# Gated cross-attention followed by a gated top-2 mixture-of-experts feed-forward block

A Trainium2 kernel in raw Bass, and a series of changes to it. Each change is traced through the code, then its result is given.

The kernel walks 16 tiles of 128 rows (two sequences each) through a software pipeline in which step s works on tiles s + 2 down to s - 4. Steps -2 to 3 and 14 to 19 are unrolled, and steps 4 to 13 run in a loop of two steps per trip. The tensor engine does projections, scores, transposes and expert matmuls into eight PSUM banks. The scalar engine copies and exponentiates, the vector engine normalises, subtracts maxima and gates, and GPSIMD does inverse roots, key masking and router weights. Counting semaphores order the engines, and many hazards are covered by a wait on a later instruction of the same in-order queue.

## The reference

~~~python
import numpy as np
import jax
import jax.numpy as jnp
def _softmax(x, axis=-1):
    return jax.nn.softmax(x, axis=axis)
def _gelu(x):
    return jax.nn.gelu(x, approximate=True)
def _silu(x):
    return jax.nn.silu(x)
def _sigmoid(x):
    return jax.nn.sigmoid(x)
def _layernorm(x, axis=-1, eps=1e-05):
    m = jnp.mean(x, axis=axis, keepdims=True)
    v = jnp.var(x, axis=axis, keepdims=True)
    return (x - m) / jnp.sqrt(v + eps)
def _scatter_add(tgt, idx, src, axis=0):
    return tgt.at[idx].add(src)
def _segment_sum(src, seg, n):
    return jax.ops.segment_sum(src, seg, n)
kernel_name = 'mk_flamingo_gated_d1_seqx_r8_e16fd3'
def setup_inputs(seed: int=0):
    np.random.seed(seed)
    _w = jnp.asarray
    def _rec_inputs():
        import jax
        import jax.numpy as jnp
        _rk = jax.random.key(seed)
        x = -0.0002928 + 1 * jax.random.normal(jax.random.fold_in(_rk, 1), (32, 64, 128), jnp.float32)
        _lenS = 64 - jax.random.randint(jax.random.fold_in(_rk, 7), (32,), 0, max(1, 64 // 4) + 1, jnp.int32)
        _lenS2 = 64 - jax.random.randint(jax.random.fold_in(_rk, 8), (32,), 0, max(1, 64 // 4) + 1, jnp.int32)
        _ctx_1024P = jax.random.normal(jax.random.fold_in(_rk, 11), (32, 16, 128), jnp.float32)
        _ctx_1024c = jax.random.dirichlet(jax.random.fold_in(_rk, 511), 0.3 * jnp.ones((16,), jnp.float32), (32, 64))
        _ctx_1024t = jnp.einsum('bsk,bkd->bsd', _ctx_1024c, _ctx_1024P)
        _ctx_1024t = _ctx_1024t * jax.lax.rsqrt(jnp.mean(jnp.square(_ctx_1024t)) + 1e-12) * 0.953939
        ctx_1024 = 2.81802e-05 + 1.00001 * (_ctx_1024t + 0.3 * jax.random.normal(jax.random.fold_in(_rk, 611), (32, 64, 128), jnp.float32))
        _g = jax.random.normal(jax.random.fold_in(_rk, 9001), (2, 1), jnp.float32)
        _g = jnp.sign(_g) * jnp.maximum(jnp.abs(_g), 1.0) + (_g == 0) * 1.0
        g_xattn = _g[0]
        g_ffn = _g[1]
        return (x, ctx_1024, g_xattn, g_ffn)
    x, ctx_1024, g_xattn, g_ffn = _rec_inputs()
    def _L0_xattn_setup():
        import jax, jax.numpy as jnp
        import numpy as np
        D_MODEL = 128
        N_HEADS = 16
        HEAD_DIM = D_MODEL // N_HEADS
        key = jax.random.key(seed)
        k1, k2, k3, k4, k5, k6 = jax.random.split(key, 6)
        B, T_q, T_kv = (4, 128, 512)
        s = 1.0 / np.sqrt(D_MODEL)
        return {'query': jax.random.normal(k1, (B, T_q, D_MODEL), dtype=jnp.float32), 'kv_source': jax.random.normal(k2, (B, T_kv, D_MODEL), dtype=jnp.float32), 'w_q': jax.random.normal(k3, (D_MODEL, D_MODEL), dtype=jnp.float32) * s, 'w_k': jax.random.normal(k4, (D_MODEL, D_MODEL), dtype=jnp.float32) * s, 'w_v': jax.random.normal(k5, (D_MODEL, D_MODEL), dtype=jnp.float32) * s, 'w_o': jax.random.normal(k6, (D_MODEL, D_MODEL), dtype=jnp.float32) * s}
    _L0_xattn_all = _L0_xattn_setup()
    _L0_xattn_in = {k: v for k, v in _L0_xattn_all.items() if k in ('w_q', 'w_k', 'w_v', 'w_o')}
    del _L0_xattn_all
    def _L0_ffn_setup():
        import jax, jax.numpy as jnp
        import numpy as np
        B, S, D = (2, 128, 128)
        E, K, F, FS = (8, 2, 64, 128)
        key = jax.random.key(seed)
        ks = jax.random.split(key, 9)
        s = lambda k, shape, fan: jax.random.normal(k, shape, jnp.float32) * fan ** (-0.5)
        return {'x': jax.random.normal(ks[0], (B, S, D), jnp.float32), 'Wr': s(ks[1], (D, E), D), 'Wg': s(ks[2], (E, D, F), D), 'Wu': s(ks[3], (E, D, F), D), 'Wd': s(ks[4], (E, F, D), F), 'Sg': s(ks[5], (D, FS), D), 'Su': s(ks[6], (D, FS), D), 'Sd': s(ks[7], (FS, D), FS), 'expert_bias': jnp.zeros((E,), jnp.float32)}
    _L0_ffn_all = _L0_ffn_setup()
    _L0_ffn_in = {k: v for k, v in _L0_ffn_all.items() if k in ('Wr', 'Wg', 'Wu', 'Wd', 'Sg', 'Su', 'Sd', 'expert_bias')}
    del _L0_ffn_all
    return {'x': x, 'ctx_1024': ctx_1024, 'g_xattn': g_xattn, 'g_ffn': g_ffn, 'L0_xattn_w_q': _L0_xattn_in['w_q'], 'L0_xattn_w_k': _L0_xattn_in['w_k'], 'L0_xattn_w_v': _L0_xattn_in['w_v'], 'L0_xattn_w_o': _L0_xattn_in['w_o'], 'L0_ffn_Wr': _L0_ffn_in['Wr'], 'L0_ffn_Wg': _L0_ffn_in['Wg'], 'L0_ffn_Wu': _L0_ffn_in['Wu'], 'L0_ffn_Wd': _L0_ffn_in['Wd'], 'L0_ffn_Sg': _L0_ffn_in['Sg'], 'L0_ffn_Su': _L0_ffn_in['Su'], 'L0_ffn_Sd': _L0_ffn_in['Sd'], 'L0_ffn_expert_bias': _L0_ffn_in['expert_bias']}
def reference(x, ctx_1024, g_xattn, g_ffn, L0_xattn_w_q, L0_xattn_w_k, L0_xattn_w_v, L0_xattn_w_o, L0_ffn_Wr, L0_ffn_Wg, L0_ffn_Wu, L0_ffn_Wd, L0_ffn_Sg, L0_ffn_Su, L0_ffn_Sd, L0_ffn_expert_bias):
    import jax
    import jax.numpy as jnp
    def _L0_xattn_ref(query, kv_source, w_q, w_k, w_v, w_o):
        import jax, jax.numpy as jnp
        import numpy as np
        D_MODEL = 128
        N_HEADS = 16
        HEAD_DIM = D_MODEL // N_HEADS
        B, T_q, _ = query.shape
        T_kv = kv_source.shape[1]
        q = (query @ w_q.T).reshape(B, T_q, N_HEADS, HEAD_DIM)
        k = (kv_source @ w_k.T).reshape(B, T_kv, N_HEADS, HEAD_DIM)
        v = (kv_source @ w_v.T).reshape(B, T_kv, N_HEADS, HEAD_DIM)
        scale = HEAD_DIM ** (-0.5)
        attn = jax.nn.softmax(jnp.einsum('bqhd,bkhd->bhqk', q, k) * scale, axis=-1)
        out = jnp.einsum('bhqk,bkhd->bqhd', attn, v).reshape(B, T_q, D_MODEL)
        return out @ w_o.T
    def _L0_ffn_ref(x, Wr, Wg, Wu, Wd, Sg, Su, Sd, expert_bias):
        import jax, jax.numpy as jnp
        import numpy as np
        B, S, D = (2, 128, 128)
        E, K, F, FS = (8, 2, 64, 128)
        b, s, d = x.shape
        xf = x.reshape(-1, d)
        T = xf.shape[0]
        logits = xf @ Wr + expert_bias
        top_v, top_i = jax.lax.top_k(logits, K)
        probs = jax.nn.softmax(top_v, axis=-1)
        rw = jnp.zeros_like(logits).at[jnp.arange(T)[:, None], top_i].set(probs)
        gate = jnp.einsum('td,edf->tef', xf, Wg)
        up = jnp.einsum('td,edf->tef', xf, Wu)
        h = jax.nn.silu(gate) * up
        eo = jnp.einsum('tef,efd->ted', h, Wd)
        out = jnp.einsum('te,ted->td', rw, eo)
        out = out + jax.nn.silu(xf @ Sg) * (xf @ Su) @ Sd
        return out.reshape(b, s, d)
    x = x + jnp.tanh(g_xattn[0]) * _L0_xattn_ref(_layernorm(x, axis=-1), ctx_1024, L0_xattn_w_q, L0_xattn_w_k, L0_xattn_w_v, L0_xattn_w_o)
    x = x + jnp.tanh(g_ffn[0]) * _L0_ffn_ref(_layernorm(x, axis=-1), L0_ffn_Wr, L0_ffn_Wg, L0_ffn_Wu, L0_ffn_Wd, L0_ffn_Sg, L0_ffn_Su, L0_ffn_Sd, L0_ffn_expert_bias)
    return x
_drawn_inputs = setup_inputs
def setup_inputs(seed=0):
    import zlib
    import numpy as np
    out = dict(_drawn_inputs(seed))
    spreads = {'L0_ffn_expert_bias': (0.0, 0.1)}
    factors = {}
    for name, (base, spread) in spreads.items():
        noise = np.random.default_rng([zlib.crc32(name.encode()), seed]).standard_normal(out[name].shape)
        drawn = base * np.exp(spread * noise) if base else spread * noise
        out[name] = jnp.asarray(drawn.astype(out[name].dtype))
    for name, factor in factors.items():
        out[name] = (out[name] * factor).astype(out[name].dtype)
    return out
~~~

## The kernel

This version passes the check below.

~~~python
from contextlib import ExitStack
import concourse.bass as bass
from concourse import mybir
F32 = mybir.dt.float32
F32R = mybir.dt.float32r
U32 = mybir.dt.uint32
ALU = mybir.AluOpType
ACT = mybir.ActivationFunctionType
AX = mybir.AxisListType
P = 128
SEQ = 64
SEQS = P // SEQ
HEADS, HD = 16, 8
PAIRS = HEADS // 2
QUADS = 4
SCALE = HD ** -0.5
EPS = 1e-5
EXPERTS, FE, FS = 8, 64, 128
F0 = 6 * FE
F1 = 2 * FE + FS
FALL = F0 + F1
CHUNKS = FALL // P
FILL = {(0, -1): 4, (0, 0): 4, (1, 0): 4, (0, 1): 2, (1, 1): 4}
C_ID, C_MASK, C_IOTA, C_ONES, C_END = 0, 128, 132, 140, 204
A_Q, A_K, A_V, A_O, A_END = 0, 128, 256, 384, 512
E_G0, E_U0, E_R = 0, F0, 2 * F0
E_G1 = E_R + EXPERTS
E_U1 = E_G1 + F1
E_D = E_U1 + F1
E_END = E_D + CHUNKS * P
def block_kernel(nc, x, ctxT, gates, consts, w_attn, w_ffn, expert_bias, out):
    n_tiles = x.shape[0] // P
    x_tiles = x.rearrange("(t p) d -> p t d", p=P)
    out_tiles = out.rearrange("(t p) d -> t p d", p=P)
    last = n_tiles - 1
    with ExitStack() as stack:
        def sbuf(name, shape, dt=F32):
            return stack.enter_context(nc.sbuf_tensor(name, shape, dt))
        def sem(name):
            return stack.enter_context(nc.semaphore(name))
        cst = sbuf("cst", [P, C_END])
        wa = sbuf("wa", [P, A_END])
        we = sbuf("we", [P, E_END])
        we_hi = sbuf("we_hi", [P, E_D], F32R)
        we_lo = sbuf("we_lo", [P, E_D], F32R)
        bias = sbuf("bias", [P, EXPERTS])
        g_in = sbuf("g_in", [P, 2])
        g_tanh = sbuf("g_tanh", [P, 2])
        zeros = sbuf("zeros", [P, P])
        pows = sbuf("pows", [P, 3])
        ident = cst[:, C_ID:C_ID + P]
        head_mask = cst[:, C_MASK:C_MASK + 4]
        iota = cst[:, C_IOTA:C_IOTA + EXPERTS]
        x_all = sbuf("x_all", [P, n_tiles, P])
        ctx = sbuf("ctx", [P, 2, P])
        st1 = sbuf("st1", [P, 6])
        mv1 = sbuf("mv1", [P, 2])
        ve1 = sbuf("ve1", [P, 1])
        rstd1 = sbuf("rstd1", [P, 1])
        xln = sbuf("xln", [P, 2, P])
        xlnT = sbuf("xlnT", [P, P])
        qT = sbuf("qT", [P, 2, P])
        kT = sbuf("kT", [P, P])
        km = sbuf("km", [P, 2, SEQS, 4, SEQ])
        vx = sbuf("vx", [P, 2, SEQS * QUADS, 2, 48])
        row_max = sbuf("row_max", [P, HEADS])
        probs = sbuf("probs", [P, 2, HEADS, SEQ])
        pT = sbuf("pT", [P, PAIRS, P])
        rden = sbuf("rden", [P, P])
        oT = sbuf("oT", [P, P])
        st2 = sbuf("st2", [P, 6])
        mv2 = sbuf("mv2", [P, 2])
        ve2 = sbuf("ve2", [P, 1])
        rstd2 = sbuf("rstd2", [P, 1])
        x2ln = sbuf("x2ln", [P, P])
        x2h = sbuf("x2h", [P, P], F32R)
        x2l = sbuf("x2l", [P, P], F32R)
        logits = sbuf("logits", [P, EXPERTS])
        top = sbuf("top", [P, 8])
        top_at = sbuf("top_at", [P, 8], U32)
        top_atf = sbuf("top_atf", [P, 8])
        e21 = sbuf("e21", [P, 1])
        den2 = sbuf("den2", [P, 1])
        half_p = sbuf("half_p", [P, 2])
        pick = sbuf("pick", [P, 2, EXPERTS])
        rw = sbuf("rw", [P, EXPERTS + FS // FE])
        th = sbuf("th", [P, FALL])
        sg = sbuf("sg", [P, FALL])
        hu = sbuf("hu", [P, FALL])
        hw = sbuf("hw", [P, FALL])
        hT = sbuf("hT", [P, CHUNKS, P])
        def bank(name):
            return stack.enter_context(nc.psum_tensor(name, [P, 512], F32))
        ps_s = stack.enter_context(nc.psum_tensor("ps_s", [P, HEADS, SEQ], F32))
        ps_t = [bank("ps_t0"), bank("ps_t1")]
        ps_g, ps_u, ps_qkv, ps_o = bank("ps_g"), bank("ps_u"), bank("ps_qkv"), bank("ps_o")
        Q, K, V, Y2 = (ps_qkv[:, P * i:P * (i + 1)] for i in range(4))
        O, X2T, Y1 = (ps_o[:, P * i:P * (i + 1)] for i in range(3))
        XT = ps_t[0][:, 3 * P:4 * P]
        D = ps_t[1][:, 0:P]
        consts_in, attn_in, ffn_in, small_in = sem("consts_in"), sem("attn_in"), sem("ffn_in"), sem("small_in")
        x_in = [sem("x_in0"), sem("x_in1"), sem("x_in2")]
        ctx_in = [sem("ctx_in0"), sem("ctx_in1")]
        stored = sem("stored")
        zeros_set = sem("zeros_set")
        we_hi_ready, we_lo_ready = sem("we_hi_ready"), sem("we_lo_ready")
        pows_ready, vx_zeroed, rw_half, gates_ready = sem("pows_ready"), sem("vx_zeroed"), sem("rw_half"), sem("gates_ready")
        st1_done, mv1_ready, rstd1_ready, ve1_done, xln_ready = sem("st1_done"), sem("mv1_ready"), sem("rstd1_ready"), sem("ve1_done"), sem("xln_ready")
        xT_ready, xlnT_ready, qkv_ready = sem("xT_ready"), sem("xlnT_ready"), sem("qkv_ready")
        kT_ready, vx_ready, km_ready = sem("kT_ready"), sem("vx_ready"), sem("km_ready")
        s_half_done, scores_ready = sem("s_half_done"), sem("scores_ready")
        max_done = [sem("max_done0"), sem("max_done1")]
        shifted = [sem("shifted0"), sem("shifted1")]
        probs_ready = [sem("probs_ready0"), sem("probs_ready1")]
        pT_ready = [sem("pT_ready0"), sem("pT_ready1")]
        pT_copied = [sem("pT_copied0"), sem("pT_copied1")]
        den_ready, rden_done, pv_ready, oT_ready, y1_ready = sem("den_ready"), sem("rden_done"), sem("pv_ready"), sem("oT_ready"), sem("y1_ready")
        x1_done, st2_done, mv2_ready, ve2_done, rstd2_ready = sem("x1_done"), sem("st2_done"), sem("mv2_ready"), sem("ve2_done"), sem("rstd2_ready")
        x2ln_ready, x2T_ready, x2h_ready, x2l_ready = sem("x2ln_ready"), sem("x2T_ready"), sem("x2h_ready"), sem("x2l_ready")
        g_ready = [sem("g_ready0"), sem("g_ready1")]
        u_ready = [sem("u_ready0"), sem("u_ready1")]
        th_ready = [sem("th_ready0"), sem("th_ready1")]
        sg_done = [sem("sg_done0"), sem("sg_done1")]
        hu_ready = [sem("hu_ready0"), sem("hu_ready1")]
        hw_ready = [sem("hw_ready0"), sem("hw_ready1")]
        logits_done, top_done, top_ready, e21_ready = sem("logits_done"), sem("top_done"), sem("top_ready"), sem("e21_ready")
        den2_done, p1_done, p2_done = sem("den2_done"), sem("p1_done"), sem("p2_done")
        picked, rw_done = sem("picked"), sem("rw_done")
        hT_ready = [sem("hT_ready0"), sem("hT_ready1")]
        hT_copied = [sem("hT_copied0"), sem("hT_copied1")]
        y2_ready, out_ready = sem("y2_ready"), sem("out_ready")
        block = stack.enter_context(nc.Block())
        def wait(eng, semaphore, value):
            if isinstance(value, int) and value <= 0:
                return
            eng.wait_ge(semaphore, value)
        def wait_apart(eng, semaphore, value, settled):
            if not isinstance(value, int):
                eng.wait_ge(settled, 1)
            wait(eng, semaphore, value)
        def run_steps(eng, step):
            for s in range(-2, 4):
                step(s, s)
            with eng.Fori(4, last - 2, 2) as s:
                step(s, 4)
                step(s + 1, 5)
            for s in range(last - 1, last + 5):
                step(s, s)
        def exists(t):
            return 0 <= t <= last
        def tile_of(array, t):
            return array[:, bass.ds(t, 1), :].rearrange("p o d -> p (o d)")
        part = [slice(0, F0), slice(F0, FALL)]
        g_cols = [slice(E_G0, E_G0 + F0), slice(E_G1, E_G1 + F1)]
        u_cols = [slice(E_U0, E_U0 + F0 + EXPERTS), slice(E_U1, E_U1 + F1)]
        width = [F0, F1]
        chunks = [range(F0 // P), range(F0 // P, CHUNKS)]
        def gu_banks(f, k):
            if f == 1 and k == last:
                flat = ps_s[:].rearrange("p h k -> p (h k)")
                return flat[:, 0:512], flat[:, 512:1024]
            return ps_g, ps_u
        def v_window(slot, b, pair):
            c = pair % 2
            return vx[:, slot, QUADS * b + pair // 2, :, :].rearrange("p c w -> p (c w)")[:, 32 * c:32 * c + 32]
        loads = [slice(0, 2), slice(2, 4), slice(4, n_tiles)]
        @block.sync
        def _(sp):
            def load_x(i):
                sp.dma_start(x_all[:, loads[i], :], x_tiles[:, loads[i], :]).then_inc(x_in[i], 16)
            def load_context(t, k):
                if k >= 2:
                    wait(sp, qkv_ready, t - 1)
                sp.dma_start(ctx[:, k % 2, :], ctxT[:, bass.ds(t * P, P)]).then_inc(ctx_in[k % 2], 16)
            def store(t, k):
                wait(sp, out_ready, t + 1)
                sp.dma_start(out_tiles[bass.ds(t, 1), :, :].rearrange("o p d -> p (o d)"), tile_of(x_all, t)).then_inc(stored, 16)
            load_x(0)
            sp.dma_start(wa[:], w_attn).then_inc(attn_in, 16)
            def step(s, k):
                if exists(k + 2):
                    load_context(s + 2, k + 2)
                if k == -1:
                    load_x(1)
                    load_x(2)
                if exists(k - 4):
                    store(s - 4, k - 4)
            run_steps(sp, step)
            sp.wait_ge(stored, 16 * n_tiles)
        @block.scalar
        def _(act):
            act.dma_start(cst[:], consts).then_inc(consts_in, 16)
            act.dma_start(g_in[:], gates.partition_broadcast(P)).then_inc(small_in, 16)
            act.dma_start(bias[:], expert_bias.partition_broadcast(P)).then_inc(small_in, 16)
            act.dma_start(we[:], w_ffn).then_inc(ffn_in, 16)
            act.wait_ge(small_in, 32)
            act.activation(g_tanh[:], g_in[:], ACT.Tanh).then_inc(gates_ready, 1)
            act.wait_ge(vx_zeroed, 1)
            def copy_norm(t, k):
                wait(act, xT_ready, t + 1)
                act.copy(xlnT[:], XT).then_inc(xlnT_ready, 1)
            def copy_queries_and_keys(t, k):
                wait(act, qkv_ready, t + 1)
                act.copy(qT[:, k % 2, :], Q)
                act.copy(kT[:], K).then_inc(kT_ready, 1)
            def copy_values(t, k):
                if k >= 2:
                    wait(act, pv_ready, t - 1)
                for h2 in range(2):
                    rows = slice(SEQ * h2, SEQ * (h2 + 1))
                    v_copy = act.copy(vx[rows, k % 2, :, :, HD * h2:HD * (h2 + 1)],
                                      V[rows, :].rearrange("p (bg c d) -> p bg c d", c=2, d=HD))
                v_copy.then_inc(vx_ready, 1)
            def exponentials(t, k, c):
                wait(act, shifted[c], t + 1)
                half = probs[:, k % 2, 8 * c:8 * c + 8, :]
                act.activation(half, half, ACT.Exp, scale=SCALE).then_inc(probs_ready[c], 1)
            def copy_probs(t, k, c):
                wait(act, pT_ready[c], t + 1)
                act.copy(pT[:, 4 * c:4 * c + 4, :], ps_t[c][:].rearrange("p (c t) -> p c t", t=P)).then_inc(pT_copied[c], 1)
            def copy_second_norm(t, k):
                wait(act, x2T_ready, t + 1)
                act.copy(x2h[:], X2T).then_inc(x2h_ready, 1)
            def tanh(t, k, f):
                wait(act, g_ready[f], t + 1)
                act.activation(th[:, part[f]], gu_banks(f, k)[0][:, 0:width[f]], ACT.Tanh, scale=0.5).then_inc(th_ready[f], 1)
            def top_ratio(t, k):
                wait(act, top_ready, t + 1)
                act.activation(e21[:], top[:, 0:1], ACT.Exp, bias=top[:, 1:2], scale=-1.0).then_inc(e21_ready, 1)
            def copy_products(t, k, f):
                wait(act, hT_ready[f], t + 1)
                act.copy(hT[:, chunks[f][0]:chunks[f][-1] + 1, :],
                         ps_t[f][:, 0:len(chunks[f]) * P].rearrange("p (c t) -> p c t", t=P)).then_inc(hT_copied[f], 1)
            def step(s, k):
                if exists(k - 3):
                    copy_products(s - 3, k - 3, 0)
                if exists(k - 2):
                    copy_second_norm(s - 2, k - 2)
                if exists(k - 3):
                    copy_products(s - 3, k - 3, 1)
                if exists(k - 1):
                    copy_probs(s - 1, k - 1, 0)
                if exists(k + 1):
                    copy_queries_and_keys(s + 1, k + 1)
                if exists(k - 1):
                    copy_probs(s - 1, k - 1, 1)
                if exists(k - 2):
                    top_ratio(s - 2, k - 2)
                if exists(k + 1):
                    copy_values(s + 1, k + 1)
                if exists(k + 2):
                    copy_norm(s + 2, k + 2)
                if exists(k - 2):
                    tanh(s - 2, k - 2, 0)
                if exists(k):
                    exponentials(s, k, 0)
                    exponentials(s, k, 1)
                if exists(k - 2):
                    tanh(s - 2, k - 2, 1)
            run_steps(act, step)
        @block.gpsimd
        def _(pool):
            pool.memset(pows[:, 0:1], -0.5)
            pool.memset(pows[:, 2:3], EPS)
            pool.memset(pows[:, 1:2], -1.0).then_inc(pows_ready, 1)
            pool.memset(rw[:], 0.5).then_inc(rw_half, 1)
            pool.wait_ge(pows_ready, 1)
            pool.wait_ge(rw_half, 1)
            pool.wait_ge(consts_in, 16)
            def inverse_root(t, mv, ve, rstd, mv_ready, ve_done, rstd_ready):
                wait(pool, mv_ready, t + 1)
                pool.tensor_tensor(ve[:], mv[:, 1:2], pows[:, 2:3], ALU.add).then_inc(ve_done, 1)
                wait(pool, ve_done, t + 1)
                pool.tensor_tensor(rstd[:], ve[:], pows[:, 0:1], ALU.pow).then_inc(rstd_ready, 1)
            def masked_keys(t, k):
                wait(pool, kT_ready, t + 1)
                keys = kT[:].rearrange("p (b o k) -> p b o k", b=SEQS, o=1).broadcast_to([P, SEQS, 4, SEQ])
                mask = head_mask.rearrange("p (o j u) -> p o j u", o=1, u=1).broadcast_to([P, SEQS, 4, SEQ])
                pool.tensor_tensor(km[:, k % 2, :, :, :], keys, mask, ALU.mult).then_inc(km_ready, 1)
            def router_weights(t, k):
                wait_apart(pool, e21_ready, t + 1, pows_ready)
                pool.tensor_scalar(den2[:], e21[:], 2.0, 2.0, ALU.mult, ALU.add).then_inc(den2_done, 1)
                wait(pool, den2_done, t + 1)
                pool.tensor_tensor(half_p[:, 0:1], den2[:], pows[:, 1:2], ALU.pow).then_inc(p1_done, 1)
                wait_apart(pool, top_ready, t + 1, pows_ready)
                pool.tensor_copy(top_atf[:], top_at[:])
                wait(pool, p1_done, t + 1)
                pool.tensor_tensor(half_p[:, 1:2], e21[:], half_p[:, 0:1], ALU.mult).then_inc(p2_done, 1)
                wait_apart(pool, p2_done, t + 1, pows_ready)
                for i in range(2):
                    pick_i = pool.tensor_scalar(pick[:, i, :], iota, top_atf[:, i:i + 1], half_p[:, i:i + 1],
                                                ALU.is_equal, ALU.mult)
                pick_i.then_inc(picked, 1)
                wait(pool, picked, t + 1)
                pool.tensor_tensor(rw[:, 0:EXPERTS], pick[:, 0, :], pick[:, 1, :], ALU.add).then_inc(rw_done, 1)
            def weigh(t, k, f):
                if f == 0:
                    wait(pool, rw_done, t + 1)
                wait(pool, hu_ready[f], t + 1)
                e0, e1 = part[f].start // FE, part[f].stop // FE
                pool.tensor_tensor(hw[:, part[f]].rearrange("p (e f) -> p e f", f=FE),
                                   hu[:, part[f]].rearrange("p (e f) -> p e f", f=FE),
                                   rw[:, e0:e1].rearrange("p (e o) -> p e o", o=1).broadcast_to([P, e1 - e0, FE]),
                                   ALU.mult).then_inc(hw_ready[f], 1)
            def step(s, k):
                if exists(k - 2):
                    inverse_root(s - 2, mv2, ve2, rstd2, mv2_ready, ve2_done, rstd2_ready)
                if exists(k - 3):
                    weigh(s - 3, k - 3, 1)
                if exists(k + 2):
                    inverse_root(s + 2, mv1, ve1, rstd1, mv1_ready, ve1_done, rstd1_ready)
                if exists(k + 1):
                    masked_keys(s + 1, k + 1)
                if exists(k - 2):
                    router_weights(s - 2, k - 2)
                    weigh(s - 2, k - 2, 0)
            run_steps(pool, step)
        @block.vector
        def _(dve):
            dve.memset(zeros[:], 0.0).then_inc(zeros_set, 1)
            dve.memset(vx[:], 0.0).then_inc(vx_zeroed, 1)
            def split_weights():
                dve.wait_ge(ffn_in, 16)
                dve.tensor_copy(we_hi[:], we[:, 0:E_D]).then_inc(we_hi_ready, 1)
                dve.wait_ge(we_hi_ready, 1)
                dve.tensor_tensor(we_lo[:], we[:, 0:E_D], we_hi[:].bitcast(F32), ALU.subtract).then_inc(we_lo_ready, 1)
            def first_stats(t, k):
                for i, tiles in enumerate(loads):
                    if k == tiles.start:
                        dve.wait_ge(x_in[i], 16)
                dve.bn_stats(st1[:], tile_of(x_all, t)).then_inc(st1_done, 1)
            def first_mean(t, k):
                if not exists(k - 4):
                    dve.wait_ge(st1_done, k + 1)
                dve.bn_aggr(mv1[:], st1[:]).then_inc(mv1_ready, 1)
            def first_norm(t, k):
                wait(dve, rstd1_ready, t + 1)
                dve.tensor_scalar(xln[:, k % 2, :], tile_of(x_all, t), mv1[:, 0:1], rstd1[:, 0:1], ALU.subtract, ALU.mult) \
                   .then_inc(xln_ready, 1)
            def maximum(t, k, c):
                if c == 0:
                    wait(dve, scores_ready, t + 1)
                heads = slice(8 * c, 8 * c + 8)
                dve.tensor_reduce(row_max[:, heads], ps_s[:, heads, :], AX.X, ALU.max).then_inc(max_done[c], 1)
            def shift(t, k, c):
                wait(dve, max_done[c], t + 1)
                heads = slice(8 * c, 8 * c + 8)
                dve.tensor_tensor(probs[:, k % 2, heads, :], ps_s[:, heads, :],
                                  row_max[:, heads].rearrange("p (h o) -> p h o", o=1).broadcast_to([P, 8, SEQ]),
                                  ALU.subtract).then_inc(shifted[c], 1)
            def inverse_denominators(t, k):
                wait(dve, den_ready, t + 1)
                dve.reciprocal(rden[:], D).then_inc(rden_done, 1)
            def attention_output(t, k):
                wait(dve, pv_ready, t + 1)
                wait(dve, rden_done, t + 1)
                dve.tensor_tensor(oT[:], O, rden[:], ALU.mult).then_inc(oT_ready, 1)
            def first_residual(t, k):
                if k == 0:
                    dve.wait_ge(gates_ready, 1)
                wait(dve, y1_ready, t + 1)
                dve.scalar_tensor_tensor(tile_of(x_all, t), Y1, g_tanh[:, 0:1], tile_of(x_all, t),
                                         ALU.mult, ALU.add).then_inc(x1_done, 1)
            def second_stats(t, k):
                wait_apart(dve, x1_done, t + 1, gates_ready)
                dve.bn_stats(st2[:], tile_of(x_all, t)).then_inc(st2_done, 1)
            def second_mean(t, k):
                wait_apart(dve, st2_done, t + 1, gates_ready)
                dve.bn_aggr(mv2[:], st2[:]).then_inc(mv2_ready, 1)
            def second_norm(t, k):
                wait(dve, rstd2_ready, t + 1)
                dve.tensor_scalar(x2ln[:], tile_of(x_all, t), mv2[:, 0:1], rstd2[:, 0:1], ALU.subtract, ALU.mult) \
                   .then_inc(x2ln_ready, 1)
            def second_norm_rest(t, k):
                wait(dve, x2h_ready, t + 1)
                dve.tensor_tensor(x2l[:], X2T, x2h[:].bitcast(F32), ALU.subtract).then_inc(x2l_ready, 1)
            def router_top(t, k):
                if k == 0:
                    dve.wait_ge(small_in, 32)
                wait(dve, u_ready[0], t + 1)
                dve.tensor_tensor(logits[:], ps_u[:, F0:F0 + EXPERTS], bias[:], ALU.add).then_inc(logits_done, 1)
                wait_apart(dve, logits_done, t + 1, gates_ready)
                dve.max(top[:], logits[:]).then_inc(top_done, 1)
            def router_index(t, k):
                wait_apart(dve, top_done, t + 1, gates_ready)
                dve.max_index(top_at[:], top[:], logits[:]).then_inc(top_ready, 1)
            def gated(t, k, f):
                wait(dve, th_ready[f], t + 1)
                dve.scalar_tensor_tensor(sg[:, part[f]], th[:, part[f]], 1.0, gu_banks(f, k)[0][:, 0:width[f]],
                                         ALU.add, ALU.mult).then_inc(sg_done[f], 1)
            def gated_up(t, k, f):
                if f == 1:
                    wait(dve, u_ready[f], t + 1)
                wait(dve, sg_done[f], t + 1)
                dve.tensor_tensor(hu[:, part[f]], sg[:, part[f]], gu_banks(f, k)[1][:, 0:width[f]], ALU.mult) \
                   .then_inc(hu_ready[f], 1)
            def second_residual(t, k):
                wait(dve, y2_ready, t + 1)
                dve.scalar_tensor_tensor(tile_of(x_all, t), Y2, g_tanh[:, 1:2], tile_of(x_all, t),
                                         ALU.mult, ALU.add).then_inc(out_ready, 1)
            def step(s, k):
                if exists(k + 2):
                    first_stats(s + 2, k + 2)
                if exists(k - 2):
                    first_residual(s - 2, k - 2)
                    second_stats(s - 2, k - 2)
                if exists(k - 3):
                    gated(s - 3, k - 3, 1)
                if exists(k - 2):
                    second_mean(s - 2, k - 2)
                if exists(k - 3):
                    gated_up(s - 3, k - 3, 1)
                if exists(k - 2):
                    second_norm(s - 2, k - 2)
                if exists(k - 4):
                    second_residual(s - 4, k - 4)
                if exists(k + 2):
                    first_mean(s + 2, k + 2)
                if exists(k):
                    maximum(s, k, 0)
                if exists(k - 2):
                    second_norm_rest(s - 2, k - 2)
                if exists(k):
                    maximum(s, k, 1)
                    shift(s, k, 0)
                if exists(k - 2):
                    router_top(s - 2, k - 2)
                if exists(k):
                    shift(s, k, 1)
                if exists(k - 2):
                    router_index(s - 2, k - 2)
                if exists(k + 2):
                    first_norm(s + 2, k + 2)
                if exists(k - 1):
                    inverse_denominators(s - 1, k - 1)
                    attention_output(s - 1, k - 1)
                if exists(k - 2):
                    gated(s - 2, k - 2, 0)
                    gated_up(s - 2, k - 2, 0)
                if k == -1:
                    split_weights()
            run_steps(dve, step)
        @block.tensor
        def _(pe):
            def keep_warm(count, bank):
                for _ in range(count):
                    pe.matmul(bank[:, 0:P], zeros[:], zeros[:], start=True, stop=True)
            def norm_transposed(t, k):
                if k == 0:
                    pe.wait_ge(consts_in, 16)
                wait(pe, xln_ready, t + 1)
                pe.transpose(XT, xln[:, k % 2, :], ident).then_inc(xT_ready, 1)
            def projections(t, k):
                if k == 0:
                    pe.wait_ge(attn_in, 16)
                wait(pe, ctx_in[k % 2], (t - (k % 2)) * 8 + 16)
                if exists(k - 5):
                    wait(pe, out_ready, t - 4)
                else:
                    wait(pe, vx_ready, t)
                wait(pe, xlnT_ready, t + 1)
                pe.matmul(K, wa[:, A_K:A_K + P], ctx[:, k % 2, :], start=True, stop=True)
                pe.matmul(Q, wa[:, A_Q:A_Q + P], xlnT[:], start=True, stop=True)
                for b in range(SEQS):
                    for h2 in range(2):
                        mm = pe.matmul(V[SEQ * h2:SEQ * (h2 + 1), SEQ * b:SEQ * (b + 1)],
                                       ctx[:, k % 2, SEQ * b:SEQ * (b + 1)], wa[:, A_V + SEQ * h2:A_V + SEQ * (h2 + 1)],
                                       start=True, stop=True, tile_position=(0, SEQ * h2))
                mm.then_inc(qkv_ready, 1)
            def scores(t, k, half):
                if half == 0:
                    if k == last:
                        wait(pe, shifted[1], t)
                    wait(pe, km_ready, t + 1)
                else:
                    wait(pe, s_half_done, t + 1)
                for b in range(SEQS):
                    for quad in (half, half + 2):
                        rows = slice(32 * quad, 32 * quad + 32)
                        cols = slice(SEQ * b, SEQ * (b + 1))
                        mm = pe.matmul(ps_s[cols, 4 * quad:4 * quad + 4, :], qT[rows, k % 2, cols], km[rows, k % 2, b, :, :],
                                       start=True, stop=True, tile_position=(32 * quad, SEQ * b))
                mm.then_inc(scores_ready if half else s_half_done, 1)
            def probs_transposed(t, k, c):
                if c == 0 and not exists(k - 2):
                    wait(pe, xlnT_ready, min(t + 3, n_tiles))
                if exists(k - 2):
                    wait(pe, hT_copied[c], t - 1)
                wait(pe, probs_ready[c], t + 1)
                for i in range(4):
                    h = 8 * c + 2 * i
                    mm = pe.transpose(ps_t[c][:, P * i:P * (i + 1)],
                                      probs[:, k % 2, h:h + 2, :].rearrange("p h k -> p (h k)"), ident)
                mm.then_inc(pT_ready[c], 1)
            def denominators(t, k):
                wait(pe, pT_copied[0], t + 1)
                wait(pe, pT_copied[1], t + 1)
                for c in range(2):
                    for quad in range(QUADS):
                        mm = pe.matmul(D[32 * quad:32 * quad + 32, :], cst[:, C_ONES + 32 * c:C_ONES + 32 * (c + 1)],
                                       pT[:, 2 * quad + c, :], start=(c == 0), stop=(c == 1), tile_position=(0, 32 * quad))
                mm.then_inc(den_ready, 1)
            def weighted_values(t, k):
                if k < 4:
                    wait(pe, vx_ready, t + 1)
                for b in range(SEQS):
                    cols = slice(SEQ * b, SEQ * (b + 1))
                    for c in range(2):
                        for quad in range(QUADS):
                            pair = 2 * quad + c
                            mm = pe.matmul(O[32 * quad:32 * quad + 32, cols], v_window(k % 2, b, pair), pT[:, pair, cols],
                                           start=(c == 0), stop=(c == 1), tile_position=(0, 32 * quad))
                mm.then_inc(pv_ready, 1)
            def output_projection(t, k):
                wait(pe, oT_ready, t + 1)
                pe.matmul(Y1, oT[:], wa[:, A_O:A_O + P], start=True, stop=True).then_inc(y1_ready, 1)
            def second_norm_transposed(t, k):
                wait(pe, x2ln_ready, t + 1)
                pe.transpose(X2T, x2ln[:], ident).then_inc(x2T_ready, 1)
            def three_passes(ps, cols, ready):
                out_cols = ps[:, 0:cols.stop - cols.start]
                pe.matmul(out_cols, x2h[:], we_lo[:, cols], start=True, stop=False)
                pe.matmul(out_cols, x2h[:], we_hi[:, cols], start=False, stop=False)
                pe.matmul(out_cols, x2l[:], we_hi[:, cols], start=False, stop=True).then_inc(ready, 1)
            def gate(t, k, f):
                if f == 1 and k < last:
                    wait(pe, sg_done[0], t + 1)
                three_passes(gu_banks(f, k)[0], g_cols[f], g_ready[f])
            def up(t, k, f):
                if f == 0:
                    if k == 0:
                        pe.wait_ge(we_lo_ready, 1)
                    wait(pe, x2l_ready, t + 1)
                elif k < last:
                    wait(pe, hu_ready[0], t + 1)
                three_passes(gu_banks(f, k)[1], u_cols[f], u_ready[f])
            def products_transposed(t, k, f):
                if f == 0 and k + 4 <= last:
                    wait(pe, xlnT_ready, t + 5)
                wait(pe, hw_ready[f], t + 1)
                for i, c in enumerate(chunks[f]):
                    mm = pe.transpose(ps_t[f][:, P * i:P * (i + 1)], hw[:, P * c:P * (c + 1)], ident)
                mm.then_inc(hT_ready[f], 1)
            def down(t, k, f):
                if f == 0:
                    if exists(k + 4):
                        wait(pe, vx_ready, t + 5)
                    elif exists(k - 1):
                        wait(pe, out_ready, t)
                wait(pe, hT_copied[f], t + 1)
                for c in chunks[f]:
                    mm = pe.matmul(Y2, hT[:, c, :], we[:, E_D + P * c:E_D + P * (c + 1)],
                                   start=(c == 0), stop=(c == CHUNKS - 1))
                if f == 1:
                    mm.then_inc(y2_ready, 1)
            pe.wait_ge(zeros_set, 1)
            keep_warm(9, ps_u)
            def step(s, k):
                if exists(k):
                    scores(s, k, 1)
                if exists(k - 1):
                    probs_transposed(s - 1, k - 1, 0)
                if exists(k - 2):
                    second_norm_transposed(s - 2, k - 2)
                if exists(k - 3):
                    products_transposed(s - 3, k - 3, 1)
                if exists(k + 1):
                    projections(s + 1, k + 1)
                keep_warm(FILL.get((0, k), 0), ps_g)
                if exists(k - 1):
                    probs_transposed(s - 1, k - 1, 1)
                keep_warm(FILL.get((1, k), 0), ps_g)
                if exists(k - 2):
                    up(s - 2, k - 2, 0)
                    gate(s - 2, k - 2, 0)
                if exists(k - 1):
                    denominators(s - 1, k - 1)
                    weighted_values(s - 1, k - 1)
                if exists(k + 2):
                    norm_transposed(s + 2, k + 2)
                if exists(k + 1):
                    scores(s + 1, k + 1, 0)
                if exists(k - 3):
                    down(s - 3, k - 3, 0)
                if exists(k - 1):
                    output_projection(s - 1, k - 1)
                if exists(k - 2):
                    gate(s - 2, k - 2, 1)
                if exists(k - 3):
                    down(s - 3, k - 3, 1)
                if exists(k - 2):
                    up(s - 2, k - 2, 1)
                    products_transposed(s - 2, k - 2, 0)
            run_steps(pe, step)
def kernel(x, ctx_1024, g_xattn, g_ffn, L0_xattn_w_q, L0_xattn_w_k, L0_xattn_w_v, L0_xattn_w_o, L0_ffn_Wr,
           L0_ffn_Wg, L0_ffn_Wu, L0_ffn_Wd, L0_ffn_Sg, L0_ffn_Su, L0_ffn_Sd, L0_ffn_expert_bias):
    import numpy as np
    import concourse.bacc as bacc
    from concourse.bass_utils import run_bass_kernel_spmd
    shape = x.shape
    rows = shape[0] * shape[1]
    consts = np.zeros((P, C_END), np.float32)
    r = np.arange(P)
    consts[r, C_ID + r] = 1
    consts[r, C_MASK + r % 32 // HD] = 1
    consts[:, C_IOTA:C_IOTA + EXPERTS] = np.arange(EXPERTS)
    for c in range(2):
        for d in range(HD):
            consts[r, C_ONES + 32 * c + 16 * c + HD * (r // SEQ) + d] = 1
    wv = np.asarray(L0_xattn_w_v).reshape(PAIRS, 2, HD, P).transpose(1, 0, 2, 3).reshape(P, P)
    w_attn = np.concatenate([np.asarray(L0_xattn_w_q).T, np.asarray(L0_xattn_w_k).T, wv.T, np.asarray(L0_xattn_w_o).T], axis=1)
    def features(w, shared):
        return np.concatenate([np.asarray(w).transpose(1, 0, 2).reshape(P, EXPERTS * FE), np.asarray(shared)], axis=1)
    wg, wu = features(L0_ffn_Wg, L0_ffn_Sg), features(L0_ffn_Wu, L0_ffn_Su)
    wd = np.concatenate([np.asarray(L0_ffn_Wd).reshape(EXPERTS * FE, P), np.asarray(L0_ffn_Sd)], axis=0)
    wd = wd.reshape(CHUNKS, P, P).transpose(1, 0, 2).reshape(P, CHUNKS * P)
    w_ffn = np.concatenate([wg[:, :F0], wu[:, :F0], np.asarray(L0_ffn_Wr), wg[:, F0:], wu[:, F0:], wd], axis=1)
    arrays = {
        "x": np.asarray(x).reshape(rows, P),
        "ctxT": np.asarray(ctx_1024).reshape(rows, P).T,
        "gates": np.concatenate([np.asarray(g_xattn), np.asarray(g_ffn)]),
        "consts": consts,
        "w_attn": w_attn,
        "w_ffn": w_ffn,
        "expert_bias": np.asarray(L0_ffn_expert_bias),
    }
    arrays = {k: np.ascontiguousarray(v) for k, v in arrays.items()}
    nc = bacc.Bacc("TRN2", target_bir_lowering=False, num_devices=1)
    args = [nc.dram_tensor(k, v.shape, mybir.dt.from_np(v.dtype), kind="ExternalInput").ap() for k, v in arrays.items()]
    out = nc.dram_tensor("out", (rows, P), F32, kind="ExternalOutput").ap()
    block_kernel(nc, *args, out)
    got = run_bass_kernel_spmd(nc, [arrays], core_ids=[0])
    return got.results[0]["out"].reshape(shape)
~~~

## The check

Each version is built for the chip and then run in the instruction-level simulator with its race detector on. The run must end, and the outputs must be finite and agree with the reference within bounds. A version can fail by a data race (a PSUM bank conflict among them), a semaphore race, a deadlock, NaN or inf, wrong values, a read of memory that it has not written, or a refusal by the build. The simulator fills memory that was never written with NaN and refuses most reads of bytes that still belong to an earlier tile.

## Change 1, to the kernel above

~~~diff
--- before.py
+++ after.py
@@ -449,6 +449,8 @@
                 if k == 0:
                     pe.wait_ge(consts_in, 16)
                 wait(pe, xln_ready, t + 1)
+                if exists(k - 3):
+                    wait(pe, pT_copied[0], t - 2)
                 pe.transpose(XT, xln[:, k % 2, :], ident).then_inc(xT_ready, 1)
             def projections(t, k):
                 if k == 0:
@@ -456,8 +458,6 @@
                 wait(pe, ctx_in[k % 2], (t - (k % 2)) * 8 + 16)
                 if exists(k - 5):
                     wait(pe, out_ready, t - 4)
-                else:
-                    wait(pe, vx_ready, t)
                 wait(pe, xlnT_ready, t + 1)
                 pe.matmul(K, wa[:, A_K:A_K + P], ctx[:, k % 2, :], start=True, stop=True)
                 pe.matmul(Q, wa[:, A_Q:A_Q + P], xlnT[:], start=True, stop=True)
~~~

The change makes norm_transposed wait on pT_copied[0] from the fourth tile on and drops the vx_ready wait that projections made for the first five tiles. Two things are to be checked: whether copy_values has finished reading V of the previous tile before projections writes ps_qkv again, and whether the pT_copied[0] count that norm_transposed awaits is reached without depending on that transpose.

In the scalar step `copy_values(s + 1, k + 1)` stands ahead of `copy_norm(s + 2, k + 2)`. The reads of V for tile t - 1 are therefore issued before the copy that raises `xlnT_ready` to t + 1. The Trainium skill, page "PSUM — Partial Sum Buffer", states that the scalar queue is strict FIFO and that an increment on an engine instruction fires on its completion. `projections` keeps `wait(pe, xlnT_ready, t + 1)` in front of its first matmul, so that count covers the copies of Q, K and V of tile t - 1. Tile 0 has no earlier reader.

`norm_transposed` for tile t runs in step t - 2 and awaits count t - 2 of `pT_copied[0]`, which `copy_probs` of tile t - 3 raises. That copy waits for `probs_transposed(s - 1, k - 1, 0)`, issued near the head of the same tensor step. `denominators(s - 1, k - 1)`, printed before `norm_transposed`, has already awaited the same count. Nothing in the chain needs the transpose, so the added wait is always met.

Verdict: it passes the check.

Result: the version passed the check.

## Change 2, to the kernel above

~~~diff
--- before.py
+++ after.py
@@ -330,8 +330,10 @@
                         dve.wait_ge(x_in[i], 16)
                 dve.bn_stats(st1[:], tile_of(x_all, t)).then_inc(st1_done, 1)
             def first_mean(t, k):
-                if not exists(k - 4):
+                if k - 5 < 0:
                     dve.wait_ge(st1_done, k + 1)
+                else:
+                    wait_apart(dve, hu_ready[1], t - 4, gates_ready)
                 dve.bn_aggr(mv1[:], st1[:]).then_inc(mv1_ready, 1)
             def first_norm(t, k):
                 wait(dve, rstd1_ready, t + 1)
~~~

The change extends the st1_done wait in first_mean from the first four tiles to the first five and makes later tiles, which had no wait there, wait on hu_ready[1]. Two things are to be checked: whether hu_ready[1] reaches t - 4 only through a vector instruction issued after the bn_stats that writes st1 for tile t, and whether that gated_up is issued ahead of first_mean in the vector engine's order.

In vector step t - 2 the order is `first_stats(s + 2, k + 2)` for tile t, then `gated_up(s - 3, k - 3, 1)` for tile t - 5, then `first_mean(s + 2, k + 2)`. `hu_ready[1]` rises by one per tile, only in `gated_up` with f = 1, so count t - 4 belongs to tile t - 5. Earlier steps reach t - 5 at most. The increment is thus on an instruction behind the `bn_stats` that writes `st1`, on a strict FIFO queue. The Trainium skill, page "VectorE: DVE Perf Modes", asks for a semaphore on such a same-engine read after write, and this wait is one.

The first tile on the new branch is 5, met in step 3, where `exists(k - 3)` holds and `gated_up` of tile 0 gives count 1. In every step that takes the new branch `gated_up` with f = 1 is issued ahead of `first_mean`, so the engine does not wait there for work behind itself. Tiles 0 to 4 wait for `st1_done` of k + 1, which their own `bn_stats` supplies. The extra `gates_ready` wait in the loop was met in step 2.

Verdict: it passes the check.

Result: the version passed the check.

## Change 3, to the kernel above

~~~diff
--- before.py
+++ after.py
@@ -422,6 +422,9 @@
                     second_norm_rest(s - 2, k - 2)
                 if exists(k):
                     maximum(s, k, 1)
+                if exists(k + 2):
+                    first_norm(s + 2, k + 2)
+                if exists(k):
                     shift(s, k, 0)
                 if exists(k - 2):
                     router_top(s - 2, k - 2)
@@ -429,14 +432,19 @@
                     shift(s, k, 1)
                 if exists(k - 2):
                     router_index(s - 2, k - 2)
-                if exists(k + 2):
-                    first_norm(s + 2, k + 2)
                 if exists(k - 1):
                     inverse_denominators(s - 1, k - 1)
+                if exists(k - 2):
+                    gated(s - 2, k - 2, 0)
+                if exists(k - 1):
                     attention_output(s - 1, k - 1)
                 if exists(k - 2):
-                    gated(s - 2, k - 2, 0)
                     gated_up(s - 2, k - 2, 0)
+                if exists(k - 1):
+                    first_residual(s - 1, k - 1)
+                    second_mean(s - 1, k - 1)
+                if exists(k - 2):
+                    gated(s - 2, k - 2, 1)
                 if k == -1:
                     split_weights()
             run_steps(dve, step)
~~~

The change moves first_norm and gated for part 0 earlier in the vector engine's step and adds calls of first_residual, second_mean and gated for part 1 at its end. Two things are to be checked: whether first_residual adds Y1 into x_all exactly once for each tile, and whether second_stats of a tile is issued before any second_mean that waits on its st2_done count.

`first_residual(s - 2, k - 2)` stays in the step and the new tail issues `first_residual(s - 1, k - 1)`, so Y1 is added twice to each tile of `x_all`. The new `second_mean(s - 1, k - 1)` waits in step 1 for `st2_done` of 1, while `second_stats` of tile 0 is issued in step 2 on the same queue. Both are faults, and both lie in step 1 or later; step 0 breaks first.

In step 0 the vector order is now both calls of `maximum`, `first_norm` of tile 2, then `shift(s, k, 0)` of tile 0. `scores` of tile 1, half 0, waits on `shifted[1]` only under `if k == last`, and its `km_ready` count comes from key copies that need no `shift`. The last vector work the tensor engine awaited is `xln_ready` of 3 in `norm_transposed`, now raised before `shift`. `shift` reads heads 0-7 of `ps_s`, one 2 KiB bank, and `scores` writes heads 0-3 there. The Trainium skill, page "PSUM — Partial Sum Buffer", calls this a collision, and the values are overwritten too.

Verdict: it fails with a data race.

Result: the version failed with a data race.

~~~text
PsumBankConflict: PSUM bank conflict (core 0): PE WRITE(ps_s) and the earlier DVE READ(ps_s) both use PSUM bank 0, partitions 0-31, and nothing orders them: the earlier instruction is DVE instruction #16 and engine PE is only synchronized with DVE instructions through #15. Two engines may not access one 2048-byte PSUM bank within the same 32-partition quadrant at the same time, reads included and whether or not their bytes overlap (here partitions 0-127 on DVE and 0-63 on PE): the bank is one single-ported RAM per partition and the hardware does not arbitrate. On trn2 the NEFF runs to completion and NRT reports TRAINIUM_NC_ERROR_TYPE_PSUM_COLLISION (NRT_EXEC_COMPLETED_WITH_ERR, code 1004), a colliding read can return corrupted data and a colliding Activation or DVE write is mostly dropped; measured for every pairing of a PE write, an Activation read or write and a DVE read or write in one block, clean across quadrants and across banks. Order the two with a semaphore wait, or put them on different banks. (neuron-cc's scheduler fences such pairs, in a pass concourse does not run; Tile serializes the accesses to each PSUM bank.)
[cut]
~~~

## Change 4, on top of change 2

~~~diff
--- before.py
+++ after.py
@@ -107,7 +107,7 @@
         pows_ready, vx_zeroed, rw_half, gates_ready = sem("pows_ready"), sem("vx_zeroed"), sem("rw_half"), sem("gates_ready")
         st1_done, mv1_ready, rstd1_ready, ve1_done, xln_ready = sem("st1_done"), sem("mv1_ready"), sem("rstd1_ready"), sem("ve1_done"), sem("xln_ready")
         xT_ready, xlnT_ready, qkv_ready = sem("xT_ready"), sem("xlnT_ready"), sem("qkv_ready")
-        kT_ready, vx_ready, km_ready = sem("kT_ready"), sem("vx_ready"), sem("km_ready")
+        kT_ready, qT_ready, vx_ready, km_ready = sem("kT_ready"), sem("qT_ready"), sem("vx_ready"), sem("km_ready")
         s_half_done, scores_ready = sem("s_half_done"), sem("scores_ready")
         max_done = [sem("max_done0"), sem("max_done1")]
         shifted = [sem("shifted0"), sem("shifted1")]
@@ -199,10 +199,11 @@
             def copy_norm(t, k):
                 wait(act, xT_ready, t + 1)
                 act.copy(xlnT[:], XT).then_inc(xlnT_ready, 1)
-            def copy_queries_and_keys(t, k):
+            def copy_keys(t, k):
                 wait(act, qkv_ready, t + 1)
-                act.copy(qT[:, k % 2, :], Q)
                 act.copy(kT[:], K).then_inc(kT_ready, 1)
+            def copy_queries(t, k):
+                act.copy(qT[:, k % 2, :], Q).then_inc(qT_ready, 1)
             def copy_values(t, k):
                 if k >= 2:
                     wait(act, pv_ready, t - 1)
@@ -241,17 +242,19 @@
                 if exists(k - 1):
                     copy_probs(s - 1, k - 1, 0)
                 if exists(k + 1):
-                    copy_queries_and_keys(s + 1, k + 1)
+                    copy_keys(s + 1, k + 1)
                 if exists(k - 1):
                     copy_probs(s - 1, k - 1, 1)
                 if exists(k - 2):
                     top_ratio(s - 2, k - 2)
+                if exists(k + 2):
+                    copy_norm(s + 2, k + 2)
+                if exists(k + 1):
+                    copy_queries(s + 1, k + 1)
+                if exists(k - 2):
+                    tanh(s - 2, k - 2, 0)
                 if exists(k + 1):
                     copy_values(s + 1, k + 1)
-                if exists(k + 2):
-                    copy_norm(s + 2, k + 2)
-                if exists(k - 2):
-                    tanh(s - 2, k - 2, 0)
                 if exists(k):
                     exponentials(s, k, 0)
                     exponentials(s, k, 1)
@@ -363,10 +366,9 @@
                 wait(dve, y1_ready, t + 1)
                 dve.scalar_tensor_tensor(tile_of(x_all, t), Y1, g_tanh[:, 0:1], tile_of(x_all, t),
                                          ALU.mult, ALU.add).then_inc(x1_done, 1)
-            def second_stats(t, k):
+            def second_mean(t, k):
                 wait_apart(dve, x1_done, t + 1, gates_ready)
                 dve.bn_stats(st2[:], tile_of(x_all, t)).then_inc(st2_done, 1)
-            def second_mean(t, k):
                 wait_apart(dve, st2_done, t + 1, gates_ready)
                 dve.bn_aggr(mv2[:], st2[:]).then_inc(mv2_ready, 1)
             def second_norm(t, k):
@@ -403,13 +405,6 @@
             def step(s, k):
                 if exists(k + 2):
                     first_stats(s + 2, k + 2)
-                if exists(k - 2):
-                    first_residual(s - 2, k - 2)
-                    second_stats(s - 2, k - 2)
-                if exists(k - 3):
-                    gated(s - 3, k - 3, 1)
-                if exists(k - 2):
-                    second_mean(s - 2, k - 2)
                 if exists(k - 3):
                     gated_up(s - 3, k - 3, 1)
                 if exists(k - 2):
@@ -424,6 +419,9 @@
                     second_norm_rest(s - 2, k - 2)
                 if exists(k):
                     maximum(s, k, 1)
+                if exists(k + 2):
+                    first_norm(s + 2, k + 2)
+                if exists(k):
                     shift(s, k, 0)
                 if exists(k - 2):
                     router_top(s - 2, k - 2)
@@ -431,14 +429,19 @@
                     shift(s, k, 1)
                 if exists(k - 2):
                     router_index(s - 2, k - 2)
-                if exists(k + 2):
-                    first_norm(s + 2, k + 2)
                 if exists(k - 1):
                     inverse_denominators(s - 1, k - 1)
+                if exists(k - 2):
+                    gated(s - 2, k - 2, 0)
+                if exists(k - 1):
                     attention_output(s - 1, k - 1)
                 if exists(k - 2):
-                    gated(s - 2, k - 2, 0)
                     gated_up(s - 2, k - 2, 0)
+                if exists(k - 1):
+                    first_residual(s - 1, k - 1)
+                    second_mean(s - 1, k - 1)
+                if exists(k - 2):
+                    gated(s - 2, k - 2, 1)
                 if k == -1:
                     split_weights()
             run_steps(dve, step)
@@ -451,6 +454,8 @@
                 if k == 0:
                     pe.wait_ge(consts_in, 16)
                 wait(pe, xln_ready, t + 1)
+                if exists(k - 3):
+                    wait(pe, pT_copied[0], t - 2)
                 pe.transpose(XT, xln[:, k % 2, :], ident).then_inc(xT_ready, 1)
             def projections(t, k):
                 if k == 0:
@@ -471,9 +476,9 @@
                 mm.then_inc(qkv_ready, 1)
             def scores(t, k, half):
                 if half == 0:
-                    if k == last:
-                        wait(pe, shifted[1], t)
+                    wait(pe, shifted[1], t)
                     wait(pe, km_ready, t + 1)
+                    wait(pe, qT_ready, t + 1)
                 else:
                     wait(pe, s_half_done, t + 1)
                 for b in range(SEQS):
@@ -568,18 +573,16 @@
                     products_transposed(s - 3, k - 3, 1)
                 if exists(k + 1):
                     projections(s + 1, k + 1)
-                keep_warm(FILL.get((0, k), 0), ps_g)
                 if exists(k - 1):
                     probs_transposed(s - 1, k - 1, 1)
-                keep_warm(FILL.get((1, k), 0), ps_g)
                 if exists(k - 2):
                     up(s - 2, k - 2, 0)
                     gate(s - 2, k - 2, 0)
+                if exists(k + 2):
+                    norm_transposed(s + 2, k + 2)
                 if exists(k - 1):
                     denominators(s - 1, k - 1)
                     weighted_values(s - 1, k - 1)
-                if exists(k + 2):
-                    norm_transposed(s + 2, k + 2)
                 if exists(k + 1):
                     scores(s + 1, k + 1, 0)
                 if exists(k - 3):
~~~

The change splits the query and key copies with a new qT_ready, reorders the scalar, vector and tensor steps, adds waits in norm_transposed and scores, and drops the FILL matmuls. Two things are to be checked: whether copy_queries has read Q before projections of the next tile overwrites it, and whether the moved first_residual, second_mean and gated wait only on work that needs no later vector instruction.

`copy_queries` of tile t raises `qT_ready` to t + 1, and `scores` of tile t, half 0, awaits that in tensor step t - 1. `projections` of tile t + 1 comes in step t, so Q has been read. V of tile t is covered for the first tiles by the `vx_ready` wait in `projections` of tile t + 1, which asks for count t + 1. Later `probs_transposed` of tile t - 1, ahead of `projections`, awaits `exponentials`, which follow `copy_values` of tile t on the FIFO scalar queue. The moved `norm_transposed` awaits `pT_copied[0]` before it writes `ps_t[0]`, and `scores` awaits `shifted[1]` before it writes `ps_s`.

In step s `first_residual` needs `output_projection` of tile s - 1. That needs `oT_ready` from `attention_output` and, through `scores`, `shifted[1]`; both vector instructions stand earlier in the step. `second_mean` waits on `x1_done` and `st2_done`, raised directly ahead. The final `gated` needs `tanh` of part 1, hence `gate`, which awaits `sg_done[0]` from the earlier `gated`; the `exponentials` ahead of that `tanh` need only `shifted`. The dropped FILL matmuls carried no semaphore.

Verdict: it passes the check.

Result: the version passed the check.

## Change 5, on top of change 4

~~~diff
--- before.py
+++ after.py
@@ -20,7 +20,6 @@
 F1 = 2 * FE + FS
 FALL = F0 + F1
 CHUNKS = FALL // P
-FILL = {(0, -1): 4, (0, 0): 4, (1, 0): 4, (0, 1): 2, (1, 1): 4}
 C_ID, C_MASK, C_IOTA, C_ONES, C_END = 0, 128, 132, 140, 204
 A_Q, A_K, A_V, A_O, A_END = 0, 128, 256, 384, 512
 E_G0, E_U0, E_R = 0, F0, 2 * F0
@@ -463,8 +462,6 @@
                 wait(pe, ctx_in[k % 2], (t - (k % 2)) * 8 + 16)
                 if exists(k - 5):
                     wait(pe, out_ready, t - 4)
-                else:
-                    wait(pe, vx_ready, t)
                 wait(pe, xlnT_ready, t + 1)
                 pe.matmul(K, wa[:, A_K:A_K + P], ctx[:, k % 2, :], start=True, stop=True)
                 pe.matmul(Q, wa[:, A_Q:A_Q + P], xlnT[:], start=True, stop=True)
~~~

The change deletes the constant FILL and drops the vx_ready wait that projections made for the first five tiles. Two things are to be checked: whether copy_queries has read Q of the previous tile before projections writes ps_qkv, and whether copy_values has read V of the previous tile before that same write, for each of those tiles.

`copy_queries` of tile t - 1 raises `qT_ready` to t, and `scores` of tile t - 1, half 0, awaits it one tensor step before `projections` of tile t. Q is read in time for all of these tiles. No remaining line evaluates `FILL`.

For V, scalar step -1 issues `copy_keys` of tile 0, `copy_norm` of tile 1, `copy_queries` of tile 0 and only then `copy_values` of tile 0. `projections` of tile 1, in tensor step 0, now waits on `ctx_in[1]` and on `xlnT_ready` of 2, which `copy_norm` raises two places before the V copies. The furthest scalar work awaited by then is `copy_queries`, through `qT_ready` of 1. `probs_transposed`, whose `probs_ready` wait covers V for tiles 2 to 4, does not exist in step 0, since tile -1 does not.

So `pe.matmul(K, ...)` may write `ps_qkv` while the scalar engine reads V from the same bank on partitions 0-63. That is a collision although the columns differ, and the V matmuls behind it overwrite the data itself.

Verdict: it fails with a data race.

Result: the version failed with a data race.

~~~text
PsumBankConflict: PSUM bank conflict (core 0): PE WRITE(ps_qkv) and the earlier Activation READ(ps_qkv) both use PSUM bank 6, partitions 0-31, and nothing orders them: the earlier instruction is Activation instruction #10 and engine PE is only synchronized with Activation instructions through #9. Two engines may not access one 2048-byte PSUM bank within the same 32-partition quadrant at the same time, reads included and whether or not their bytes overlap (here partitions 0-63 on Activation and 0-127 on PE): the bank is one single-ported RAM per partition and the hardware does not arbitrate. On trn2 the NEFF runs to completion and NRT reports TRAINIUM_NC_ERROR_TYPE_PSUM_COLLISION (NRT_EXEC_COMPLETED_WITH_ERR, code 1004), a colliding read can return corrupted data and a colliding Activation or DVE write is mostly dropped; measured for every pairing of a PE write, an Activation read or write and a DVE read or write in one block, clean across quadrants and across banks. Order the two with a semaphore wait, or put them on different banks. (neuron-cc's scheduler fences such pairs, in a pass concourse does not run; Tile serializes the accesses to each PSUM bank.)
[cut]
~~~

## Change 6, to the kernel above

~~~diff
--- before.py
+++ after.py
@@ -566,18 +566,16 @@
                     products_transposed(s - 3, k - 3, 1)
                 if exists(k + 1):
                     projections(s + 1, k + 1)
-                keep_warm(FILL.get((0, k), 0), ps_g)
                 if exists(k - 1):
                     probs_transposed(s - 1, k - 1, 1)
-                keep_warm(FILL.get((1, k), 0), ps_g)
                 if exists(k - 2):
                     up(s - 2, k - 2, 0)
                     gate(s - 2, k - 2, 0)
+                if exists(k + 2):
+                    norm_transposed(s + 2, k + 2)
                 if exists(k - 1):
                     denominators(s - 1, k - 1)
                     weighted_values(s - 1, k - 1)
-                if exists(k + 2):
-                    norm_transposed(s + 2, k + 2)
                 if exists(k + 1):
                     scores(s + 1, k + 1, 0)
                 if exists(k - 3):
~~~

The change removes the two FILL-driven keep_warm calls from the tensor engine's step and moves norm_transposed ahead of denominators and weighted_values. Two things are to be checked: whether gate and the other users of ps_g need nothing from the removed matmuls, and whether copy_probs has read ps_t[0] before norm_transposed writes XT in that bank.

`keep_warm` issues matmuls of `zeros` into `bank[:, 0:P]` with `start=True` and neither waits nor increments. `gate` starts `ps_g` afresh with its own `start=True` pass, and `tanh` and `gated` read the bank only behind `g_ready`. Nothing needs the removed matmuls.

In step 1 `probs_transposed` of tile 0, part 0, fills all 512 columns of `ps_t[0]`, and `copy_probs` of tile 0 reads them as the first scalar instruction of that step. `denominators` holds the wait on `pT_copied[0]`, but it now comes after `norm_transposed` of tile 3. Ahead of that transpose the tensor engine has awaited `probs_ready[0]` and `probs_ready[1]` of 1, raised by `exponentials` in scalar step 0, and `xln_ready` of 4, raised by `first_norm`, which does not depend on `copy_probs`. `up` and `gate` do not exist yet in step 1.

`XT` is columns 384 to 511 of `ps_t[0]`. The transpose therefore may write the bank during the scalar read, a collision in one PSUM bank, and it may overwrite the fourth head pair before it is copied.

Verdict: it fails with a data race.

Result: the version failed with a data race.

~~~text
PsumBankConflict: PSUM bank conflict (core 0): PE WRITE(ps_t0) and the earlier Activation READ(ps_t0) both use PSUM bank 2, partitions 0-31, and nothing orders them: the earlier instruction is Activation instruction #19 and engine PE is only synchronized with Activation instructions through #18. Two engines may not access one 2048-byte PSUM bank within the same 32-partition quadrant at the same time, reads included and whether or not their bytes overlap (here partitions 0-127 on Activation and 0-127 on PE): the bank is one single-ported RAM per partition and the hardware does not arbitrate. On trn2 the NEFF runs to completion and NRT reports TRAINIUM_NC_ERROR_TYPE_PSUM_COLLISION (NRT_EXEC_COMPLETED_WITH_ERR, code 1004), a colliding read can return corrupted data and a colliding Activation or DVE write is mostly dropped; measured for every pairing of a PE write, an Activation read or write and a DVE read or write in one block, clean across quadrants and across banks. Order the two with a semaphore wait, or put them on different banks. (neuron-cc's scheduler fences such pairs, in a pass concourse does not run; Tile serializes the accesses to each PSUM bank.)
[cut]
~~~
